# Two-layer graph neural network with edge and node MLPs on 128 graphs

A Trainium2 kernel in raw Bass, and a series of changes to it. Each change is traced through the code, then its result is given.

The kernel processes 128 graphs of 64 nodes as 16 chunks of 512 columns (`NC` and `CH`), in a sequence of blocks in which every engine has its own instruction stream. An early block transposes inputs and adjacency, aggregates neighbours in `bank[3]`, applies the first layer's weights and stores the masked adjacency `adM` to `adM_d` in DRAM. A later block normalises the node features and builds, per edge, a variance from the matmuls in `bank[2]`, `bank[3]` and `bank[6]`, which ends as standard deviations in `sE` and their reciprocals in `rE`. Later blocks form and sum the edge messages, and then run the node network and its layer norm. Many buffers alternate by parity, and explicit semaphores with counted waits order the engines and the DMA transfers.

## The inputs

The reference program's inputs, by name, type and shape:

~~~text
x: float32 [128, 64, 128]
adj: float32 [128, 64, 64]
L0_gnn_W: float32 [128, 128]
L0_gnn_b: float32 [128]
L0_gnn_gamma: float32 [128]
L0_gnn_beta: float32 [128]
L1_gnn_We1: float32 [256, 128]
L1_gnn_be1: float32 [128]
L1_gnn_ge: float32 [128]
L1_gnn_bge: float32 [128]
L1_gnn_We2: float32 [128, 128]
L1_gnn_be2: float32 [128]
L1_gnn_Wn1: float32 [256, 128]
L1_gnn_bn1: float32 [128]
L1_gnn_gn: float32 [128]
L1_gnn_bgn: float32 [128]
L1_gnn_Wn2: float32 [128, 128]
L1_gnn_bn2: float32 [128]
~~~

## The kernel

This version passes the check below. Parts that the changes do not touch are left out, as marked.

~~~python
from contextlib import ExitStack
import numpy as np
import concourse.bass as bass
from concourse import mybir
F32 = mybir.dt.float32
F32R = mybir.dt.float32r
ACT = mybir.ActivationFunctionType
ALU = mybir.AluOpType
AX = mybir.AxisListType
P = 128
NB = 128
N = 64
D = 128
GB = 4
NG = NB // GB
JH = 2
JW = N // JH
Q = P // JW
T = N // Q
GE = JH * GB * T
CH = 512
NC = NB * N // CH
PAIRS = CH // P
EPS0, EPS1 = 1e-3, 1e-5
C_ID, C_OFF, C_OFFE, C_CEN, C_NB, C_BM, C_ROW, C_SEL = 0, 128, 256, 384, 512, 1024, 1032, 1034
C_ALL = C_SEL + T * P
TB = 4
AW = N // TB
R_B, R_A, R_S, R_C = 0, 2 * JW, 2 * JW + 2 * AW, 2 * JW + 2 * AW + 4 * GB
R_END = R_C + 2
CT = 2
CW = CT * GB * D
CK = JH * T // CT
LAG = 4
RING = 8
OPERAND = {c: (c,) for c in range(GB)}
TURN = 7
def constants():
    c = np.zeros((P, C_ALL), np.float32)
    eye = np.eye(P, dtype=np.float32)
    c[:, C_ID:C_ID + P] = eye
    c[:, C_OFF:C_OFF + P] = 1 - eye
    c[:, C_CEN:C_CEN + P] = eye - 1.0 / D
    e = np.arange(P)
    q, jj = e // JW, e % JW
    for jh in range(JH):
        for g in range(GB):
            for t in range(T):
                c[:, C_OFFE + (jh * GB + g) * T + t] = Q * t + q != JW * jh + jj
    for b in range(2):
        for jh in range(JH):
            c[N * b + JW * jh + jj, C_NB + (b * JH + jh) * P + e] = 1
    for part in range(4):
        for g in range(GB):
            c[R_S + GB * part + g, C_BM + 4 * (part % 2) + g] = 1
    for part in range(2):
        c[R_C + part, C_BM + 4 * part:C_BM + 4 * part + GB] = 1
    c[:R_C, C_ROW], c[R_C:, C_ROW + 1] = 1, 1
    sel = c[:, C_SEL:].reshape(P, T, P)
    sel[R_C:R_END] = 1
    for t in range(T):
# ... lines 62 to 74 left out
def build(nc, x, adj, consts, w, out):
    with ExitStack() as ctx:
        def sb(name, shape, dt=F32):
            return ctx.enter_context(nc.sbuf_tensor(name, shape, dt))
        def sem(name):
            return ctx.enter_context(nc.semaphore(name))
        psum = ctx.enter_context(nc.psum_tensor("psum", [P, 8 * 512], F32))
# ... lines 82 to 106 left out
        adM_d = nc.dram_tensor("adM_d", [NC, P, CH], F32, kind="Internal").ap()
        s_d = nc.dram_tensor("s_d", [NG, JH, 2, GB * T, P], F32, kind="Internal").ap()
        x_d = nc.dram_tensor("x_d", [NG, 2 * P, GB * D], F32, kind="Internal").ap()
# ... lines 110 to 113 left out
        with nc.Block() as block:
            @block.sync
            def _(sp):
                n = 0
                for dst, src in ([(cst[:], consts[:, 0:C_SEL]), (big[:, 0:T * P], consts[:, C_SEL:C_ALL]),
                                  (wt["W"][:], w["L0_gnn_W"]), (wt["Wa"][:], w["L1_gnn_We1"][0:D, :]),
                                  (wt["Wb"][:], w["L1_gnn_We1"][D:2 * D, :]), (wt["We2"][:], w["L1_gnn_We2"]),
                                  (wt["Wna"][:], w["L1_gnn_Wn1"][0:D, :]), (wt["Wnb"][:], w["L1_gnn_Wn1"][D:2 * D, :]),
                                  (wt["Wn2"][:], w["L1_gnn_Wn2"]),
                                  (ge_b[:], w["L1_gnn_ge"].partition_broadcast(P)),
                                  (bge_b[:], w["L1_gnn_bge"].partition_broadcast(P)),
                                  (be2_b[:], w["L1_gnn_be2"].partition_broadcast(P))]):
                    sp.dma_start(dst, src).then_inc(w_in, 16)
                    n += 16
                assert n == 16 * 12
            @block.gpsimd
            def _(pool):
                for name, c in col_of.items():
                    pool.dma_start(cols[:, c:c + 1], w[name].unsqueeze(1)).then_inc(c_in, 16)
            @block.tensor
            def _(pe):
                pe.wait_ge(w_in, 192)
                pe.wait_ge(c_in, 128)
                pe.matmul(bank[0][:, 0:2], cst[:, C_CEN:C_CEN + P], cols[:, BE1:BE1 + 2], start=True, stop=True).then_inc(w_psum, 1)
                pe.wait_ge(w_cols, 1)
                pe.matmul(bank[1][:, 0:D], cols[:, BE1C:BE1C + 1].broadcast_to([P, P]), ident, start=True, stop=True).then_inc(w_psum, 1)
                pe.matmul(bank[4][:, 0:D], cols[:, BN1C:BN1C + 1].broadcast_to([P, P]), ident, start=True, stop=True)
                pe.transpose(bank[2][:, 0:D], wt["We2"][:], ident)
                pe.transpose(bank[2][:, D:2 * D], be2_b[:], ident).then_inc(w_psum, 1)
                pe.wait_ge(w_cols, 2)
                pe.matmul(bank[3][:, 0:D], turned[:, 0:D], wt["Wnb"][:], start=True, stop=True, skip_group_check=True)
                pe.matmul(bank[3][:, D:2 * D], turned[:, D:2 * D], wt["Wnb"][:], start=False, stop=True,
                          skip_group_check=True).then_inc(w_psum, 1)
            @block.scalar
            def _(act):
                act.wait_ge(w_in, 192)
                for jh in range(JH):
                    act.copy(pick[jh][0:R_END, :], big[0:R_END, 0:T * P]).then_inc(w_done, 1)
                act.wait_ge(w_row, 6 + 2 * GB)
                act.copy(nodes[1][R_S:R_END, :].rearrange("p (b n) -> p b n", b=TB),
                         big[R_S:R_END, 5400:5400 + GB * D].unsqueeze(1).broadcast_to([R_END - R_S, TB, GB * D]))
            @block.vector
            def _(v):
# ... lines 157 to 162 left out
                for i, name in enumerate(("Wa", "Wb", "Wna", "Wnb")):
                    m = cols[:, MEAN4 + i:MEAN4 + i + 1]
                    v.tensor_reduce(m, wt[name][:], AX.X, ALU.add).then_inc(w_ready, 1)
                    v.wait_ge(w_ready, r + 1)
                    v.tensor_scalar(m, m, 1.0 / D, None, ALU.mult).then_inc(w_ready, 1)
                    v.wait_ge(w_ready, r + 2)
                    v.tensor_scalar(wt[name][:], wt[name][:], m, None, ALU.subtract).then_inc(w_ready, 1)
# ... lines 170 to 179 left out
                be1_g, row_b = big[rows, 4800:4800 + D], big[rows, 4600:4600 + D]
                v.tensor_tensor(be1_g, bank[1][rows, 0:D], ge_b[rows, :], ALU.mult).then_inc(w_row, 1)
                v.wait_ge(w_psum, 4)
                v.tensor_copy(bn1_b[:], bank[4][:, 0:D])
                v.tensor_copy(wt["We2"][:], bank[3][:, 0:D])
                v.tensor_copy(be2_b[:], bank[3][:, D:2 * D])
                v.wait_ge(w_row, 1)
                v.tensor_scalar(be1_g, be1_g, cst[rows, C_ROW + 1:C_ROW + 2], None, ALU.mult).then_inc(w_row, 1)
                v.wait_ge(w_row, 2)
                v.scalar_tensor_tensor(out=row_b, in0=bge_b[rows, :], scalar=cst[rows, C_ROW:C_ROW + 1], in1=be1_g,
                                       op0=ALU.mult, op1=ALU.add).then_inc(w_row, 1)
                v.wait_ge(w_row, 3)
                hi, lo, hi_g = big[rows, 5000:5000 + D], big[rows, 5200:5200 + D], big[rows, 5400:5400 + GB * D]
# ... lines 193 to 197 left out
                for g in range(GB):
                    v.tensor_scalar(hi_g[:, D * g:D * g + D], hi, cst[rows, C_BM + g:C_BM + g + 1], None, ALU.mult).then_inc(w_row, 1)
                v.wait_ge(w_row, 6 + GB)
                for g in range(GB):
                    v.scalar_tensor_tensor(out=hi_g[:, D * g:D * g + D], in0=lo, scalar=cst[rows, C_BM + 4 + g:C_BM + 5 + g],
                                           in1=hi_g[:, D * g:D * g + D], op0=ALU.mult, op1=ALU.add).then_inc(w_row, 1)
                v.wait_ge(w_row, 6 + 2 * GB)
                v.tensor_copy(nodes[0][rows, :].rearrange("p (b n) -> p b n", b=TB),
                              hi_g.unsqueeze(1).broadcast_to([R_END - R_S, TB, GB * D]))
        xin = [hT[:, CH * k:CH * k + CH] for k in range(NC)]
        adin = [big[:, 512 * i:512 + 512 * i] for i in range(4)]
        lin = [rE[:, 256 * k:256 + 256 * k] for k in range(NC)]
        adT = [big[:, 2560 + 512 * i:3072 + 512 * i] for i in range(2)]
        adM = [big[:, 3584 + 512 * i:4096 + 512 * i] for i in range(2)]
        yT = [big[:, 4608 + 512 * i:5120 + 512 * i] for i in range(2)]
        bn = wblk[:, 0:NB * 6]
        sc = Xf
        in0 = [sem(f"in0_{i}") for i in range(2)]
        z0, t_done, xT_done, adT_done, y_done, yT_done, h_done, hT_done, bn_done = map(
            sem, ("z0", "t_done", "xT_done", "adT_done", "y_done", "yT_done", "h_done", "hT_done", "bn_done"))
        adM_out = [sem(f"adM_out{i}") for i in range(2)]
        x_rows = x.rearrange("b n d -> (b n) d")
        t_banks = [(bank[0], bank[1], bank[2]), (bank[5], bank[6], bank[7])]
        with nc.Block() as block:
            @block.sync
            def _(sp):
                sp.wait_ge(z0, 1)
                for k2 in range(NC // 2):
                    p = k2 % 2
                    if k2 >= 2:
                        sp.wait_ge(t_done, 2 * k2 - 2)
                    sp.dma_start(hT[:, 2 * CH * k2:2 * CH * k2 + 2 * CH].rearrange("p (c d) -> p c d", d=D),
                                 x_rows[2 * CH * k2:2 * CH * k2 + 2 * CH, :].rearrange("(c p) d -> p c d", p=P)).then_inc(in0[p], 16)
                    for b2 in range(2):
                        sp.dma_start(big[N * b2:N * b2 + N, 2 * CH * p:2 * CH * p + 2 * CH]
                                     .rearrange("p (c b j) -> p c b j", b=2, j=N)[:, :, b2, :],
                                     adj[16 * k2:16 * k2 + 16].rearrange("(c b) i j -> b i c j", b=2)[b2]).then_inc(in0[p], 16)
                    for k in (2 * k2, 2 * k2 + 1):
                        for jh in range(JH):
                            sp.dma_start(lin[k][:, P * jh:P * jh + P].rearrange("p (q j) -> p q j", q=Q),
                                         adj[8 * k:8 * k + 8].rearrange("g (t q) (h j) -> h (g t) q j", q=Q, h=JH)[jh]).then_inc(in0[p], 16)
            @block.tensor
            def _(pe):
                def turn(k):
                    p = k % 4
                    x_bank, ad_bank, lin_bank = t_banks[k % 2]
                    pe.wait_ge(in0[k // 2 % 2], 112 * (k // 4 + 1))
                    if k >= 2:
                        pe.wait_ge(xT_done, k - 1)
                        pe.wait_ge(adT_done, k - 1)
                    for c in range(4):
                        pe.transpose(x_bank[:, 128 * c:128 * c + 128], xin[k][:, 128 * c:128 * c + 128], ident)
                        pe.transpose(ad_bank[:, 128 * c:128 * c + 128], adin[p][:, 128 * c:128 * c + 128], ident)
                    for jh in range(JH):
                        last = pe.transpose(lin_bank[:, P * jh:P * jh + P], lin[k][:, P * jh:P * jh + P], ident)
                    last.then_inc(t_done, 1)
                def neighbours(k):
                    p = k % 2
                    pe.wait_ge(adT_done, k + 1)
                    if k >= 1:
                        pe.wait_ge(yT_done, k)
                    for c in range(4):
                        last = pe.matmul(bank[3][:, 128 * c:128 * c + 128], xin[k][:, 128 * c:128 * c + 128],
                                         adT[p][:, 128 * c:128 * c + 128], start=True, stop=True)
                    last.then_inc(y_done, 1)
                def product(k):
                    pe.wait_ge(yT_done, k + 1)
                    if k >= 1:
                        pe.wait_ge(hT_done, k)
                    pe.matmul(bank[4][:], wt["W"][:], yT[k % 2], start=True, stop=True).then_inc(h_done, 1)
                for k in range(NC + 2):
                    if k < NC:
                        turn(k)
                    if 1 <= k <= NC:
                        neighbours(k - 1)
                    if k >= 2:
                        product(k - 2)
            @block.scalar
            def _(act):
                for k in range(NC + 2):
                    if k < NC:
                        act.wait_ge(t_done, k + 1)
                        act.copy(x1T[:, CH * k:CH * k + CH], t_banks[k % 2][0][:]).then_inc(xT_done, 1)
                    if 1 <= k <= NC:
                        act.wait_ge(adT_done, k)
                        act.dma_start(adM_d[k - 1], adM[(k - 1) % 2]).then_inc(adM_out[(k - 1) % 2], 16)
                        act.wait_ge(y_done, k)
                        if k >= 3:
                            act.wait_ge(h_done, k - 2)
                        act.copy(yT[(k - 1) % 2], bank[3][:]).then_inc(yT_done, 1)
                    if k >= 2:
                        act.wait_ge(h_done, k - 1)
                        act.activation(hT[:, CH * (k - 2):CH * (k - 1)], bank[4][:], ACT.Identity,
                                       bias=cols[:, B0:B0 + 1]).then_inc(hT_done, 1)
                for p in range(2):
                    act.wait_ge(adM_out[p], 16 * (NC // 2))
            @block.vector
            def _(v):
                for k in range(NC + 2):
                    p = k % 2
                    if k < NC:
                        v.wait_ge(t_done, k + 1)
                        if k >= 2:
                            v.wait_ge(y_done, k - 1)
                            v.wait_ge(adM_out[p], 16 * (k // 2))
                        _, ad_bank, lin_bank = t_banks[p]
                        v.tensor_copy(adT[p], ad_bank[:])
                        v.tensor_tensor(adM[p].rearrange("p (c n) -> p c n", n=P), ad_bank[:].rearrange("p (c n) -> p c n", n=P),
                                        cst[:, C_OFF:C_OFF + P].unsqueeze(1).broadcast_to([P, PAIRS, P]), ALU.mult)
                        v.tensor_tensor(wE[:, 256 * k:256 * k + 256].rearrange("p (c h r) -> p c h r", c=2, h=JH),
                                        lin_bank[:, 0:256].rearrange("p (h c r) -> p c h r", c=2, h=JH),
                                        cst[:, C_OFFE:C_OFFE + P].rearrange("p (h r) -> p h r", h=JH)
                                        .unsqueeze(1).broadcast_to([P, 2, JH, GB * T]), ALU.mult).then_inc(adT_done, 1)
                    if k >= 2:
                        v.wait_ge(hT_done, k - 1)
                        for b in range(8 * (k - 2), 8 * (k - 1)):
                            last = v.bn_stats(bn[:, 6 * b:6 * b + 6], hT[:, N * b:N * b + N])
                        last.then_inc(bn_done, 1)
            @block.gpsimd
            def _(pool):
                pool.memset(big[:, 0:4 * CH], 0.0).then_inc(z0, 1)
        a_dve, a_var, a_sd = map(sem, ("a_dve", "a_var", "a_sd"))
        with nc.Block() as block:
            @block.vector
            def _(v):
                n = 0
                def then(ins):
                    nonlocal n
                    n += 1
                    ins.then_inc(a_dve, 1)
                    v.wait_ge(a_dve, n)
                st = bn.rearrange("p (b s) -> p b s", s=6)
                me, ve, mo, vo = (st[:, :, i] for i in (1, 2, 4, 5))
                mean, var, tmp = big[:, 0:128], big[:, 128:256], big[:, 256:384]
                scale, shift = sc[:, 0:128], sc[:, 128:256]
                then(v.tensor_tensor(mean, me, mo, ALU.add))
                then(v.tensor_tensor(tmp, me, mo, ALU.subtract))
                then(v.tensor_tensor(tmp, tmp, tmp, ALU.mult))
                then(v.tensor_tensor(var, ve, vo, ALU.add))
                then(v.tensor_scalar(var, var, 1.0 / N, None, ALU.mult))
                then(v.tensor_scalar(mean, mean, 0.5, None, ALU.mult))
                v.scalar_tensor_tensor(out=var, in0=tmp, scalar=0.25, in1=var, op0=ALU.mult, op1=ALU.add).then_inc(a_var, 1)
                v.wait_ge(a_sd, 1)
                then(v.reciprocal(scale, tmp))
                then(v.tensor_scalar(scale, scale, cols[:, GAM:GAM + 1], None, ALU.mult))
                then(v.tensor_tensor(tmp, mean, scale, ALU.mult))
                v.tensor_scalar(shift, tmp, -1.0, cols[:, BET:BET + 1], ALU.mult, ALU.add)
            @block.scalar
            def _(act):
                act.wait_ge(a_var, 1)
                act.activation(big[:, 256:384], big[:, 128:256], ACT.Sqrt, bias=cols[:, EPSC:EPSC + 1]).then_inc(a_sd, 1)
        AT = [big[:, 0 + 512 * i:512 + 512 * i] for i in range(2)]
        BT = [big[:, 1024 + 512 * i:1536 + 512 * i] for i in range(2)]
        A2 = [big[:, 2048 + 512 * i:2560 + 512 * i] for i in range(2)]
        B2 = [big[:, 3072 + 512 * i:3584 + 512 * i] for i in range(2)]
        nbs = [big[:, 4096 + 4 * i:4100 + 4 * i] for i in range(2)]
        b2s = [big[:, 4112 + 16 * i:4128 + 16 * i] for i in range(2)]
        sE = hT[:, 0:NG * GE]
        ab_psum, ab_done, nb_psum, nb_done, gram_done, add_done, var_done, sq_done, st_psum, st_hi, st_done = map(
            sem, ("ab_psum", "ab_done", "nb_psum", "nb_done", "gram_done", "add_done", "var_done", "sq_done",
                  "st_psum", "st_hi", "st_done"))
        s_out = [sem(f"s_out{i}") for i in range(2)]
        hm_done, hn_done, silu_done, x1_done = map(sem, ("hm_done", "hn_done", "silu_done", "x1_done"))
        def store_s(sp, k):
            sp.wait_ge(st_done, 2 * k + 2)
            for part, src in enumerate((Xhi[k % 2], Xlo[k % 2])):
                for jh in range(JH):
                    sp.dma_start(s_d[4 * k:4 * k + 4, jh, part].rearrange("c r e -> r c e"),
                                 src[GB * T * jh:GB * T * (jh + 1), :].bitcast(F32).rearrange("p (c e) -> p c e", e=P)
                                 ).then_inc(s_out[k % 2], 16)
        half = lambda k: slice(256 * (k % 2), 256 * (k % 2) + 256)
        with nc.Block() as block:
            @block.gpsimd
            def _(pool):
                pool.memset(wblk[:], 0.0)
            @block.tensor
            def _(pe):
                def ab(k):
                    pe.wait_ge(x1_done, k + 1)
                    if k >= 2:
                        pe.wait_ge(ab_done, 4 * k - 4)
                    a_bank, b_bank = bank[4 * (k % 2)], bank[4 * (k % 2) + 1]
                    pe.matmul(a_bank[:], wt["Wa"][:], x1T[:, CH * k:CH * k + CH], start=True, stop=True)
                    pe.matmul(b_bank[:], wt["Wb"][:], x1T[:, CH * k:CH * k + CH], start=True, stop=True).then_inc(ab_psum, 1)
                def gram(k):
                    p = k % 2
                    pe.wait_ge(ab_done, 4 * k + 4)
                    if k >= 2:
                        pe.wait_ge(var_done, k - 1)
                    for gg in range(2):
                        if gg == 1:
                            if k >= 1:
                                pe.wait_ge(add_done, 2 * k - 1)
                            for c in range(PAIRS):
                                last = pe.matmul(bank[6][:, c:c + 1], B2[p][:, P * c:P * c + P], ones[:, 0:1],
                                                 start=(c == 0), stop=True, skip_group_check=True)
                            last.then_inc(nb_psum, 1)
                        o = bank[2 + p][:, 128 * gg:128 * gg + 128]
                        view = lambda m: m[:, 256 * gg:256 * gg + 256].rearrange("p (g t q) -> p q g t", g=GB, q=Q)
                        for q in range(Q):
                            pe.matmul(o[JW * q:JW * q + JW, :], ones[:, 0:JW],
                                      view(A2[p])[:, q].unsqueeze(1).broadcast_to([P, JH, GB, T]),
                                      start=(gg == 0), stop=False, skip_group_check=True)
                        for jh in range(JH):
                            for g in range(GB):
                                for q in range(Q):
                                    c0 = (jh * GB + g) * T
                                    b0 = 256 * gg + N * g + JW * jh
                                    pe.matmul(o[JW * q:JW * q + JW, c0:c0 + T], BT[p][:, b0:b0 + JW],
                                              view(AT[p])[:, q, g], start=False, stop=True, skip_group_check=True)
                    pe.wait_ge(nb_done, k + 1)
                    for b in range(2):
                        for jh in range(JH):
                            o = bank[6][:, 64:80].rearrange("p (c h d b) -> p h b c d", h=JH, d=2, b=2)[:, jh, b]
                            m = C_NB + (b * JH + jh) * P
                            last = pe.matmul(o, cst[:, m:m + P], nbs[p].rearrange("p (c d) -> p c d", d=2),
                                             start=(b + jh == 0), stop=True, skip_group_check=True)
                    last.then_inc(gram_done, 1)
                def turn(k):
                    pe.wait_ge(sq_done, k + 1)
                    if k >= 1:
                        pe.wait_ge(st_done, k)
                    for c in range(2):
                        last = pe.transpose(bank[7][:, 256 * (k % 2) + P * c:256 * (k % 2) + P * c + P],
                                            sE[:, 256 * k + P * c:256 * k + P * c + P], ident)
                    last.then_inc(st_psum, 1)
                for k in range(NC + 3):
                    if k < NC:
# ... lines 426 to 431 left out
            def _(act):
                def silu(k):
                    h = hT[:, CH * k:CH * k + CH]
                    act.wait_ge(hn_done, k + 1)
                    act.activation(h, h, ACT.Silu).then_inc(silu_done, 1)
                silu(0)
                silu(1)
                for k in range(NC + 4):
                    if k < NC:
                        p = k % 2
                        a_bank, b_bank = bank[4 * p], bank[4 * p + 1]
                        act.wait_ge(ab_psum, k + 1)
                        if k >= 2:
                            act.wait_ge(gram_done, k - 1)
                        act.mul(AT[p], a_bank[:], 2.0).then_inc(ab_done, 1)
                        act.activation(A2[p], a_bank[:], ACT.Square).then_inc(ab_done, 1)
                        act.activation(BT[p], b_bank[:], ACT.Identity, bias=cols[:, BE1C:BE1C + 1]).then_inc(ab_done, 1)
                        act.activation(B2[p], b_bank[:], ACT.Square, bias=cols[:, BE1C:BE1C + 1]).then_inc(ab_done, 1)
                    if 2 <= k <= NC + 1:
                        act.wait_ge(var_done, k - 1)
                        act.activation(sE[:, 256 * (k - 2):256 * (k - 1)], rE[:, 256 * (k - 2):256 * (k - 1)], ACT.Sqrt,
                                       bias=cols[:, EPSC + 1:EPSC + 2]).then_inc(sq_done, 1)
                    if k >= 4:
                        batch = (k - 4) // 2
                        act.wait_ge(st_psum, k - 3)
                        if batch >= 2:
                            act.wait_ge(s_out[batch % 2], 64 * (batch // 2))
                        act.copy(Xhi[batch % 2][:, half(k - 4)], bank[7][:, half(k - 4)]).then_inc(st_hi, 1)
                    if k + 2 < NC:
                        silu(k + 2)
            @block.vector
            def _(v):
                def normalise(k):
                    h = hT[:, CH * k:CH * k + CH].rearrange("p (b n) -> p b n", n=N)
                    nb = CH // N
                    scale, shift = (sc[:, 128 * i + nb * k:128 * i + nb * k + nb].unsqueeze(2).broadcast_to([P, nb, N]) for i in range(2))
                    v.tensor_tensor(h, h, scale, ALU.mult).then_inc(hm_done, 1)
                    v.wait_ge(hm_done, k + 1)
                    v.tensor_tensor(h, h, shift, ALU.add).then_inc(hn_done, 1)
                def add_x(k):
                    c = slice(CH * k, CH * k + CH)
                    v.wait_ge(silu_done, k + 1)
                    v.tensor_tensor(x1T[:, c], x1T[:, c], hT[:, c], ALU.add).then_inc(x1_done, 1)
                for k in range(3):
                    normalise(k)
                add_x(0)
                add_x(1)
                for k in range(NC + 3):
                    if k < NC:
                        c = slice(256 * k, 256 * k + 256)
                        v.wait_ge(nb_psum, k + 1)
                        v.tensor_copy(nbs[k % 2], bank[6][:, 0:PAIRS]).then_inc(nb_done, 1)
                    if k + 2 < NC:
                        add_x(k + 2)
                    if k + 3 < NC:
                        normalise(k + 3)
                    if k >= 3:
                        batch = (k - 3) // 2
                        v.wait_ge(st_hi, k - 2)
                        v.tensor_tensor(Xlo[batch % 2][:, half(k - 3)], bank[7][:, half(k - 3)],
                                        Xhi[batch % 2][:, half(k - 3)].bitcast(F32), ALU.subtract).then_inc(st_done, 1)
                    if k < NC:
                        v.wait_ge(gram_done, k + 1)
                        b2 = bank[6][:, 64:80]
                        v.tensor_copy(b2s[k % 2], b2).then_inc(add_done, 1)
                        v.wait_ge(add_done, 2 * k + 1)
                        v.tensor_tensor(rE[:, c].rearrange("p (c t) -> p c t", t=T),
                                        bank[2 + k % 2][:, 0:256].rearrange("p (c t) -> p c t", t=T),
                                        b2s[k % 2].unsqueeze(2).broadcast_to([P, 2 * JH * GB, T]), ALU.add).then_inc(add_done, 1)
                        v.wait_ge(add_done, 2 * k + 2)
                        v.tensor_scalar(rE[:, c], rE[:, c], 1.0 / D, 0.0, ALU.mult, ALU.max).then_inc(var_done, 1)
                    if 1 <= k <= NC:
                        v.wait_ge(sq_done, k)
                        v.reciprocal(rE[:, 256 * (k - 1):256 * k], sE[:, 256 * (k - 1):256 * k])
            @block.sync
            def _(sp):
                for k in range(NC // 2 - 1):
                    store_s(sp, k)
        gsT = hT
# ... lines 511 to 518 left out
        def chunk(c):
            return c // (CK // JH), CT * (c % (CK // JH))
        with nc.Block() as block:
            @block.sync
            def _(sp):
                def load(g, par):
                    sp.wait_ge(x_lo, g + 1)
                    sp.dma_start(x_d[bass.ds(g, 1)].rearrange("o (p h) n -> (o p) h n", h=2),
                                 X2[par][:].bitcast(F32).rearrange("p (h n) -> p h n", h=2)).then_inc(x_out, 16)
                    for jh in range(JH):
                        if not (isinstance(g, int) and g < 1):
                            sp.wait_ge(h_ready, g * CK + (CK // JH * (jh + 1) - CK))
                        elif jh == 0:
                            sp.wait_ge(s_out[0], 64)
                        for part in range(2):
                            r0 = R_S + 2 * GB * part
                            sp.dma_start(pick[jh][r0:r0 + 2 * GB, :].bitcast(F32),
                                         s_d[bass.ds(g, 1), jh, part].rearrange("o (g t) e -> o g (t e)", g=GB)
                                         .broadcast_to([2, GB, T * P])).then_inc(op_in[jh], 16)
                        if jh == 0:
                            sp.wait_ge(x_out, g * 16 + 16)
                        sp.dma_start(nodes[jh][R_A:R_S, :].bitcast(F32).rearrange("p (b n) -> p b n", b=TB),
                                     x_d[bass.ds(g, 1), 0:P].rearrange("o (b p) n -> (o p) b n", b=TB)).then_inc(op_in[jh], 16)
                        b0 = P + 2 * JW * jh
                        sp.dma_start(nodes[jh][R_B:R_A, :].bitcast(F32).rearrange("p (b n) -> p b n", b=TB),
                                     x_d[bass.ds(g, 1), b0:b0 + 2 * JW].rearrange("o p n -> (o p) n")
                                     .unsqueeze(1).broadcast_to([2 * JW, TB, GB * D])).then_inc(op_in[jh], 16)
                load(0, 0)
                store_s(sp, NC // 2 - 1)
                load(1, 1)
                for p in range(2):
                    sp.wait_ge(s_out[p], 64 * (NC // 4))
                with sp.Fori(0, NG // 2 - 1) as i:
                    load(i * 2 + 2, 0)
                    load(i * 2 + 3, 1)
            LOADS = 4 * 16
            @block.gpsimd
            def _(pool):
                def operand(g):
                    pool.wait_ge(x_psum, g)
                    pool.tensor_copy(x1s[:], x1T[:, bass.ds(g * (GB * N), GB * N)]).then_inc(x1s_ready, 1)
                    pool.wait_ge(x1s_ready, g + 1)
                def split(g, par):
                    pool.wait_ge(xf_ready, g + 1)
                    pool.tensor_tensor(Xlo[par], Xf[:], Xhi[par].bitcast(F32), ALU.subtract).then_inc(x_lo, 1)
                    pool.wait_ge(x_lo, g + 1)
                def weights(g, jh):
                    if not (isinstance(g, int) and g < 1):
                        pool.wait_ge(sum_done, g * CK + (CK // JH * (jh + 1) - CK))
                    half = GB * T * 32
                    for q in range(Q):
                        src = wE[JW * q:JW * q + JW, bass.ds(g * GE + GB * T * jh, GB * T)].rearrange("p (g h t) -> p g h t", g=GB, h=2)
                        whole = wblk[JW * q:JW * q + JW, half * jh:half * jh + half]
                        dst = bass.AP(whole.tensor, whole.offset + 8 * q,
                                      [list(whole.ap[0]), [T * 32, GB], [8 * 32, 2], [33, 8]])
                        pool.tensor_copy(dst, src).then_inc(w_blk, 1)
                        pool.wait_ge(w_blk, g * (2 * Q) + (Q * jh + q + 1))
                def group(g, par, last=False):
                    weights(g, 0)
                    if not last:
                        operand(g + 1)
                        split(g + 1, 1 - par)
                    weights(g, 1)
                operand(0)
                split(0, 0)
                group(0, 0)
                with pool.Fori(0, NG // 2 - 1) as i:
                    group(i * 2 + 1, 1)
                    group(i * 2 + 2, 0)
                group(NG - 1, 1, last=True)
            @block.tensor
            def _(pe):
# ... lines 591 to 630 left out
                def turn(g):
# ... lines 632 to 636 left out
                    ins.then_inc(gsT_psum, 1)
                def group(g, par, first=False, last=False):
                    for c in range(CK):
                        gather(g, c)
# ... lines 641 to 660 left out
            def _(v):
                def group(g, par, half):
                    for c in range(CK):
                        jh, t0 = chunk(c)
                        k = g * CK + c
                        v.wait_ge(h_ready, k + 1)
                        if not (isinstance(k, int) and k < RING):
                            v.wait_ge(sum_done, k - (RING - 1))
                        r = rE[:, bass.ds(g * GE + GB * T * jh, GB * T)].rearrange("p (g t) -> p t g", t=T)[:, t0:t0 + CT, :]
                        v.tensor_tensor(z[c % RING].rearrange("p (t g f) -> p t g f", g=GB, f=D),
                                        hbuf[c % 2].rearrange("p (t g f) -> p t g f", g=GB, f=D),
                                        r.unsqueeze(3).broadcast_to([P, CT, GB, D]), ALU.mult).then_inc(z_ready, 1)
                steps(v, NG, group, 2, 0)
            @block.scalar
            def _(act):
# ... lines 676 to 686 left out
                def operand(g, par):
# ... lines 688 to 695 left out
                    act.copy(Xhi[par], psX[:]).then_inc(xf_ready, 1)
                def group(g, par, first=False, last=False):
                    for c in range(CK):
                        act.wait_ge(z_ready, g * CK + (c + 1))
# ... lines 700 to 720 left out
        with nc.Block() as block:
            @block.sync
            def _(sp):
                for k in range(NC):
                    if k >= 4:
                        sp.wait_ge(n_psum, k - 3)
                    sp.dma_start(adm[k % 4], adM_d[k]).then_inc(ad_in[k % 4], 16)
            @block.tensor
            def _(pe):
                for k in range(NC):
                    pe.wait_ge(ad_in[k % 4], 16 * (k // 4 + 1))
                    if k >= 2:
                        pe.wait_ge(n_done, k - 1)
                    for c in range(PAIRS):
                        o = bank[k % 2][:, P * c:P * c + P]
                        at = slice(CH * k + P * c, CH * k + P * c + P)
                        pe.matmul(o, x1T[:, at], wt["Wna"][:], start=(c == 0), stop=False, skip_group_check=True)
                        pe.matmul(o, hT[:, at], wt["We2"][:], start=False, stop=False, skip_group_check=True)
                        last = pe.matmul(o, adm[k % 4][:, P * c:P * c + P], be2_b[:], start=False, stop=True, skip_group_check=True)
                    last.then_inc(n_psum, 1)
            @block.vector
            def _(v):
                for k in range(NC):
                    v.wait_ge(n_psum, k + 1)
                    v.tensor_tensor(hc[:, CH * k:CH * k + CH].rearrange("p (c d) -> p c d", d=D),
                                    bank[k % 2][:].rearrange("p (c d) -> p c d", d=D),
                                    bn1_b[:].unsqueeze(1).broadcast_to([P, PAIRS, D]), ALU.add).then_inc(n_done, 1)
                    v.wait_ge(n_done, k + 1)
                    for c in range(PAIRS * k, PAIRS * k + PAIRS):
                        last = v.bn_stats(stats[:, 6 * c:6 * c + 6], hc[:, D * c:D * c + D])
                last.then_inc(ln_step, 1)
                v.wait_ge(ln_step, 1)
                me, ve, mo, vo = (stats.rearrange("p (b s) -> p b s", s=6)[:, :, i] for i in (1, 2, 4, 5))
                v.tensor_tensor(lnt, me, mo, ALU.subtract)
                v.tensor_tensor(lnv, ve, vo, ALU.add).then_inc(ln_step, 1)
                v.wait_ge(ln_step, 2)
                v.tensor_tensor(lnt, lnt, lnt, ALU.mult)
                v.tensor_scalar(lnv, lnv, 1.0 / D, None, ALU.mult).then_inc(ln_step, 1)
                v.wait_ge(ln_step, 3)
                v.scalar_tensor_tensor(out=lnv, in0=lnt, scalar=0.25, in1=lnv, op0=ALU.mult, op1=ALU.add).then_inc(ln_var, 1)
                v.wait_ge(ln_sd, 1)
                v.reciprocal(lnr, lnt)
            @block.scalar
            def _(act):
                act.wait_ge(ln_var, 1)
                act.activation(lnt, lnv, ACT.Sqrt, bias=cols[:, EPSC + 1:EPSC + 2]).then_inc(ln_sd, 1)
# ... lines 767 to 783 left out
        with nc.Block() as block:
            @block.vector
            def _(v):
                def body(k, p, h, stage):
                    if stage(0):
                        after(v, a_psum, k - 1)
                        r = lnr[:, bass.ds(k * PAIRS, PAIRS)].unsqueeze(2).broadcast_to([P, PAIRS, D])
                        v.tensor_tensor(hs[p].rearrange("p (c d) -> p c d", d=D),
                                        hc[:, bass.ds(k * CH, CH)].rearrange("p (c d) -> p c d", d=D), r, ALU.mult).then_inc(hs_done, 1)
                    if stage(2):
                        v.wait_ge(o_psum, k - 1)
                        after(v, t_psum, k - 3)
                        v.scalar_tensor_tensor(out=oT[p], in0=o_bank[p][:], scalar=cols[:, BN2:BN2 + 1],
                                               in1=x1T[:, bass.ds((k - 2) * CH, CH)], op0=ALU.add, op1=ALU.add).then_inc(oT_done, 1)
                rounds(v, body)
            @block.tensor
            def _(pe):
                def body(k, p, h, stage):
                    o = 1 - p
                    if stage(0):
                        pe.wait_ge(hs_done, k + 1)
                        after(pe, g2_done, k - 1)
                        for c in range(PAIRS):
                            last = pe.transpose(a_bank[p][:, P * c:P * c + P], hs[p][:, P * c:P * c + P], ident)
                        last.then_inc(a_psum, 1)
                    if stage(1):
                        pe.wait_ge(g2_done, k)
                        after(pe, oT_done, k - 2)
                        pe.matmul(o_bank[o][:], wt["Wn2"][:], g2[o], start=True, stop=True).then_inc(o_psum, 1)
                    if stage(3):
                        pe.wait_ge(oT_done, k - 2)
                        after(pe, ob_done, k - 4)
                        for c in range(PAIRS):
                            last = pe.transpose(t_bank[o][:, P * c:P * c + P], oT[o][:, P * c:P * c + P], ident)
                        last.then_inc(t_psum, 1)
                rounds(pe, body)
            @block.scalar
            def _(act):
                def body(k, p, h, stage):
                    o = 1 - p
                    if stage(0):
                        act.wait_ge(a_psum, k + 1)
                        after(act, o_psum, k - 1)
                        act.activation(g2[p], a_bank[p][:], ACT.Gelu, scale=cols[:, GN:GN + 1],
                                       bias=cols[:, BGN:BGN + 1]).then_inc(g2_done, 1)
                    if stage(3):
                        act.wait_ge(t_psum, k - 2)
                        after(act, o_out[o], (h - 2 if p == 0 else h - 1) * 16)
                        act.copy(ob[o], t_bank[o][:]).then_inc(ob_done, 1)
                rounds(act, body)
            @block.sync
            def _(sp):
                def body(k, p, h, stage):
                    if stage(3):
                        sp.wait_ge(ob_done, k - 2)
                        sp.dma_start(out_rows[bass.ds((k - 3) * CH, CH), :].rearrange("(c p) d -> p c d", p=P),
                                     ob[1 - p].rearrange("p (c d) -> p c d", d=D)).then_inc(o_out[1 - p], 16)
                rounds(sp, body)
                for p in range(2):
                    sp.wait_ge(o_out[p], 16 * (NC // 2))
NAMES = ["L0_gnn_W", "L0_gnn_b", "L0_gnn_gamma", "L0_gnn_beta", "L1_gnn_We1", "L1_gnn_be1", "L1_gnn_ge", "L1_gnn_bge",
         "L1_gnn_We2", "L1_gnn_be2", "L1_gnn_Wn1", "L1_gnn_bn1", "L1_gnn_gn", "L1_gnn_bgn", "L1_gnn_Wn2", "L1_gnn_bn2"]
def kernel(**inputs):
# ... lines 847 to 851 left out
    ap = {n: nc.dram_tensor(n, a.shape, mybir.dt.from_np(a.dtype), kind="ExternalInput").ap() for n, a in arrays.items()}
    out = nc.dram_tensor("out", (NB, N, D), F32, kind="ExternalOutput").ap()
# ... lines 854 to 857 left out
~~~

## The check

Each version is built for the chip and then run in the instruction-level simulator with its race detector on. The run must end, and the outputs must be finite and agree with the reference within bounds. A version can fail by a data race (a PSUM bank conflict among them), a semaphore race, a deadlock, NaN or inf, wrong values, a read of memory that it has not written, or a refusal by the build. The simulator fills memory that was never written with NaN and refuses most reads of bytes that still belong to an earlier tile.

## Change 1, to the kernel above

~~~diff
--- before.py
+++ after.py
@@ -213,9 +213,8 @@
         bn = wblk[:, 0:NB * 6]
         sc = Xf
         in0 = [sem(f"in0_{i}") for i in range(2)]
-        z0, t_done, xT_done, adT_done, y_done, yT_done, h_done, hT_done, bn_done = map(
-            sem, ("z0", "t_done", "xT_done", "adT_done", "y_done", "yT_done", "h_done", "hT_done", "bn_done"))
-        adM_out = [sem(f"adM_out{i}") for i in range(2)]
+        z0, t_done, xT_done, adT_done, y_done, yT_done, h_done, hT_done, bn_done, adM_out = map(
+            sem, ("z0", "t_done", "xT_done", "adT_done", "y_done", "yT_done", "h_done", "hT_done", "bn_done", "adM_out"))
         x_rows = x.rearrange("b n d -> (b n) d")
         t_banks = [(bank[0], bank[1], bank[2]), (bank[5], bank[6], bank[7])]
         with nc.Block() as block:
@@ -280,7 +279,7 @@
                         act.copy(x1T[:, CH * k:CH * k + CH], t_banks[k % 2][0][:]).then_inc(xT_done, 1)
                     if 1 <= k <= NC:
                         act.wait_ge(adT_done, k)
-                        act.dma_start(adM_d[k - 1], adM[(k - 1) % 2]).then_inc(adM_out[(k - 1) % 2], 16)
+                        act.dma_start(adM_d[k - 1], adM[(k - 1) % 2]).then_inc(adM_out, 16)
                         act.wait_ge(y_done, k)
                         if k >= 3:
                             act.wait_ge(h_done, k - 2)
@@ -289,8 +288,7 @@
                         act.wait_ge(h_done, k - 1)
                         act.activation(hT[:, CH * (k - 2):CH * (k - 1)], bank[4][:], ACT.Identity,
                                        bias=cols[:, B0:B0 + 1]).then_inc(hT_done, 1)
-                for p in range(2):
-                    act.wait_ge(adM_out[p], 16 * (NC // 2))
+                act.wait_ge(adM_out, 16 * NC)
             @block.vector
             def _(v):
                 for k in range(NC + 2):
@@ -299,7 +297,7 @@
                         v.wait_ge(t_done, k + 1)
                         if k >= 2:
                             v.wait_ge(y_done, k - 1)
-                            v.wait_ge(adM_out[p], 16 * (k // 2))
+                            v.wait_ge(adM_out, 16 * (k - 1))
                         _, ad_bank, lin_bank = t_banks[p]
                         v.tensor_copy(adT[p], ad_bank[:])
                         v.tensor_tensor(adM[p].rearrange("p (c n) -> p c n", n=P), ad_bank[:].rearrange("p (c n) -> p c n", n=P),
~~~

The two semaphores of `adM_out`, one for each `adM` buffer, become a single semaphore that every store to `adM_d` increments, and the waits are recounted. Two things are to be checked: whether the vector engine's `16 * (k - 1)` can be reached only when the store that reads `adM[p]` has finished, and whether the final `16 * NC` covers every store before the block ends.

The scalar engine issues store `k - 1` with `act.dma_start(adM_d[k - 1], adM[(k - 1) % 2]).then_inc(adM_out, 16)` after `act.wait_ge(adT_done, k)`, and its stream has no wait on `adM_out` between two stores. The vector engine raises `adT_done` to 2 in its round 1, before it waits on `adM_out` at all. Store 0 from `adM[0]` and store 1 from `adM[1]` can therefore be in flight together.

In round 2 the vector engine waits for 16 and then overwrites `adM[0]`. Each store adds its 16 in single steps from separate DMA engines. The Trainium skill's page "DMA: Bandwidth & Descriptors" states that two DMAs in flight on one semaphore can fill each other's count. Ten steps of store 0 and six of store 1 make 16 while store 0 still reads `adM[0]`. The wait does not identify its store, and on a chip `adM_d[0]` can receive round 2's data.

The final wait asks for `16 * NC`, which is 256. Sixteen stores of 16 supply exactly 256, so that wait does cover every store.

Verdict: it fails with a semaphore race.

Result: the version failed with a semaphore race.

~~~text
SemaphoreRace: DVE (I-743) waits for semaphore $118 adM_out >= 16, which can be met by Activation (I-592) (incremented it to 16) and also by Activation (I-598) (incremented it to 32): on hardware the wait may pass after either.
~~~

## Change 2, to the kernel above

~~~diff
--- before.py
+++ after.py
@@ -213,9 +213,8 @@
         bn = wblk[:, 0:NB * 6]
         sc = Xf
         in0 = [sem(f"in0_{i}") for i in range(2)]
-        z0, t_done, xT_done, adT_done, y_done, yT_done, h_done, hT_done, bn_done = map(
-            sem, ("z0", "t_done", "xT_done", "adT_done", "y_done", "yT_done", "h_done", "hT_done", "bn_done"))
-        adM_out = [sem(f"adM_out{i}") for i in range(2)]
+        z0, t_done, xT_done, adT_done, y_done, yT_done, h_done, hT_done, bn_done, adM_out = map(
+            sem, ("z0", "t_done", "xT_done", "adT_done", "y_done", "yT_done", "h_done", "hT_done", "bn_done", "adM_out"))
         x_rows = x.rearrange("b n d -> (b n) d")
         t_banks = [(bank[0], bank[1], bank[2]), (bank[5], bank[6], bank[7])]
         with nc.Block() as block:
@@ -279,8 +278,6 @@
                         act.wait_ge(t_done, k + 1)
                         act.copy(x1T[:, CH * k:CH * k + CH], t_banks[k % 2][0][:]).then_inc(xT_done, 1)
                     if 1 <= k <= NC:
-                        act.wait_ge(adT_done, k)
-                        act.dma_start(adM_d[k - 1], adM[(k - 1) % 2]).then_inc(adM_out[(k - 1) % 2], 16)
                         act.wait_ge(y_done, k)
                         if k >= 3:
                             act.wait_ge(h_done, k - 2)
@@ -289,8 +286,6 @@
                         act.wait_ge(h_done, k - 1)
                         act.activation(hT[:, CH * (k - 2):CH * (k - 1)], bank[4][:], ACT.Identity,
                                        bias=cols[:, B0:B0 + 1]).then_inc(hT_done, 1)
-                for p in range(2):
-                    act.wait_ge(adM_out[p], 16 * (NC // 2))
             @block.vector
             def _(v):
                 for k in range(NC + 2):
@@ -299,7 +294,7 @@
                         v.wait_ge(t_done, k + 1)
                         if k >= 2:
                             v.wait_ge(y_done, k - 1)
-                            v.wait_ge(adM_out[p], 16 * (k // 2))
+                            v.wait_ge(adM_out, 16 * (k - 1))
                         _, ad_bank, lin_bank = t_banks[p]
                         v.tensor_copy(adT[p], ad_bank[:])
                         v.tensor_tensor(adM[p].rearrange("p (c n) -> p c n", n=P), ad_bank[:].rearrange("p (c n) -> p c n", n=P),
@@ -316,6 +311,12 @@
             @block.gpsimd
             def _(pool):
                 pool.memset(big[:, 0:4 * CH], 0.0).then_inc(z0, 1)
+                for k in range(NC):
+                    pool.wait_ge(adT_done, k + 1)
+                    if k >= 1:
+                        pool.wait_ge(adM_out, 16 * k)
+                    pool.dma_start(adM_d[k], adM[k % 2]).then_inc(adM_out, 16)
+                pool.wait_ge(adM_out, 16 * NC)
         a_dve, a_var, a_sd = map(sem, ("a_dve", "a_var", "a_sd"))
         with nc.Block() as block:
             @block.vector
~~~

The stores of `adM` to `adM_d` move from the scalar queue to the gpsimd queue, with a single `adM_out` semaphore and a wait before each later store. Two things are to be checked: whether the scalar engine's remaining waits order its copies without `adT_done`, and whether `adM_out` at `16 * (k - 1)` means that the store reading `adM[p]` has finished.

In round `k` the scalar engine copies `t_banks[k % 2][0]` after `act.wait_ge(t_done, k + 1)`. It copies `bank[3]` into `yT[(k - 1) % 2]` after `act.wait_ge(y_done, k)` and, from round 3, `act.wait_ge(h_done, k - 2)`, which follows `product(k - 3)`, the earlier reader of that buffer. None of its instructions touches `adT` or `adM`, and `y_done` at `k` comes from `neighbours(k - 1)`, which itself waits for `adT_done` at `k`. The removed wait guarded only the store, which now stands behind `pool.wait_ge(adT_done, k + 1)`.

The gpsimd queue issues store `k` only after `pool.wait_ge(adM_out, 16 * k)`, so one store at most is in flight. In vector round `k`, the count `16 * (k - 1)` needs stores 0 to `k - 2` complete. Store `k - 1` cannot contribute, because it is not issued below that count. Store `k - 2` is the one that reads `adM[p]`.

Those stores need `adT_done` only up to `k - 1`, raised in rounds 0 to `k - 2`, so the wait is reachable. The last wait, 256, covers all sixteen stores.

Verdict: it passes the check.

Result: the version passed the check.

## Change 3, to the kernel above

~~~diff
--- before.py
+++ after.py
@@ -22,7 +22,7 @@
 NC = NB * N // CH
 PAIRS = CH // P
 EPS0, EPS1 = 1e-3, 1e-5
-C_ID, C_OFF, C_OFFE, C_CEN, C_NB, C_BM, C_ROW, C_SEL = 0, 128, 256, 384, 512, 1024, 1032, 1034
+C_ID, C_OFF, C_OFFE, C_CEN, C_JJ, C_BM, C_ROW, C_SEL = 0, 128, 256, 384, 512, 544, 552, 554
 C_ALL = C_SEL + T * P
 TB = 4
 AW = N // TB
@@ -47,9 +47,7 @@
         for g in range(GB):
             for t in range(T):
                 c[:, C_OFFE + (jh * GB + g) * T + t] = Q * t + q != JW * jh + jj
-    for b in range(2):
-        for jh in range(JH):
-            c[N * b + JW * jh + jj, C_NB + (b * JH + jh) * P + e] = 1
+    c[e, C_JJ + jj] = 1
     for part in range(4):
         for g in range(GB):
             c[R_S + GB * part + g, C_BM + 4 * (part % 2) + g] = 1
@@ -350,11 +348,11 @@
         BT = [big[:, 1024 + 512 * i:1536 + 512 * i] for i in range(2)]
         A2 = [big[:, 2048 + 512 * i:2560 + 512 * i] for i in range(2)]
         B2 = [big[:, 3072 + 512 * i:3584 + 512 * i] for i in range(2)]
-        nbs = [big[:, 4096 + 4 * i:4100 + 4 * i] for i in range(2)]
+        own = big[:, 4608:4608 + CH]
         b2s = [big[:, 4112 + 16 * i:4128 + 16 * i] for i in range(2)]
         sE = hT[:, 0:NG * GE]
-        ab_psum, ab_done, nb_psum, nb_done, gram_done, add_done, var_done, sq_done, st_psum, st_hi, st_done = map(
-            sem, ("ab_psum", "ab_done", "nb_psum", "nb_done", "gram_done", "add_done", "var_done", "sq_done",
+        ab_psum, ab_done, nb_psum, jj_done, nb_done, gram_done, add_done, var_done, sq_done, st_psum, st_hi, st_done = map(
+            sem, ("ab_psum", "ab_done", "nb_psum", "jj_done", "nb_done", "gram_done", "add_done", "var_done", "sq_done",
                   "st_psum", "st_hi", "st_done"))
         s_out = [sem(f"s_out{i}") for i in range(2)]
         hm_done, hn_done, silu_done, x1_done = map(sem, ("hm_done", "hn_done", "silu_done", "x1_done"))
@@ -382,16 +380,16 @@
                 def gram(k):
                     p = k % 2
                     pe.wait_ge(ab_done, 4 * k + 4)
+                    if k >= 1:
+                        pe.wait_ge(jj_done, k)
+                    for gg in range(2):
+                        last = pe.matmul(bank[6][:, 256 * gg:256 * gg + 256], ones[:],
+                                         B2[p][:, 256 * gg:256 * gg + 256].rearrange("p (g h j) -> p h g j", g=GB, h=JH),
+                                         start=(gg == 0), stop=True, skip_group_check=True)
+                    last.then_inc(nb_psum, 1)
                     if k >= 2:
                         pe.wait_ge(var_done, k - 1)
                     for gg in range(2):
-                        if gg == 1:
-                            if k >= 1:
-                                pe.wait_ge(add_done, 2 * k - 1)
-                            for c in range(PAIRS):
-                                last = pe.matmul(bank[6][:, c:c + 1], B2[p][:, P * c:P * c + P], ones[:, 0:1],
-                                                 start=(c == 0), stop=True, skip_group_check=True)
-                            last.then_inc(nb_psum, 1)
                         o = bank[2 + p][:, 128 * gg:128 * gg + 128]
                         view = lambda m: m[:, 256 * gg:256 * gg + 256].rearrange("p (g t q) -> p q g t", g=GB, q=Q)
                         for q in range(Q):
@@ -403,15 +401,8 @@
                                 for q in range(Q):
                                     c0 = (jh * GB + g) * T
                                     b0 = 256 * gg + N * g + JW * jh
-                                    pe.matmul(o[JW * q:JW * q + JW, c0:c0 + T], BT[p][:, b0:b0 + JW],
+                                    last = pe.matmul(o[JW * q:JW * q + JW, c0:c0 + T], BT[p][:, b0:b0 + JW],
                                               view(AT[p])[:, q, g], start=False, stop=True, skip_group_check=True)
-                    pe.wait_ge(nb_done, k + 1)
-                    for b in range(2):
-                        for jh in range(JH):
-                            o = bank[6][:, 64:80].rearrange("p (c h d b) -> p h b c d", h=JH, d=2, b=2)[:, jh, b]
-                            m = C_NB + (b * JH + jh) * P
-                            last = pe.matmul(o, cst[:, m:m + P], nbs[p].rearrange("p (c d) -> p c d", d=2),
-                                             start=(b + jh == 0), stop=True, skip_group_check=True)
                     last.then_inc(gram_done, 1)
                 def turn(k):
                     pe.wait_ge(sq_done, k + 1)
@@ -442,7 +433,7 @@
                         a_bank, b_bank = bank[4 * p], bank[4 * p + 1]
                         act.wait_ge(ab_psum, k + 1)
                         if k >= 2:
-                            act.wait_ge(gram_done, k - 1)
+                            act.wait_ge(nb_psum, k - 1)
                         act.mul(AT[p], a_bank[:], 2.0).then_inc(ab_done, 1)
                         act.activation(A2[p], a_bank[:], ACT.Square).then_inc(ab_done, 1)
                         act.activation(BT[p], b_bank[:], ACT.Identity, bias=cols[:, BE1C:BE1C + 1]).then_inc(ab_done, 1)
@@ -480,7 +471,10 @@
                     if k < NC:
                         c = slice(256 * k, 256 * k + 256)
                         v.wait_ge(nb_psum, k + 1)
-                        v.tensor_copy(nbs[k % 2], bank[6][:, 0:PAIRS]).then_inc(nb_done, 1)
+                        v.tensor_tensor(own.rearrange("p (c j) -> p c j", j=JW), bank[6][:].rearrange("p (c j) -> p c j", j=JW),
+                                        cst[:, C_JJ:C_JJ + JW].unsqueeze(1).broadcast_to([P, CH // JW, JW]), ALU.mult).then_inc(jj_done, 1)
+                        v.wait_ge(jj_done, k + 1)
+                        v.tensor_reduce(b2s[k % 2], own.rearrange("p (c j) -> p c j", j=JW), AX.X, ALU.add).then_inc(nb_done, 1)
                     if k + 2 < NC:
                         add_x(k + 2)
                     if k + 3 < NC:
@@ -492,13 +486,11 @@
                                         Xhi[batch % 2][:, half(k - 3)].bitcast(F32), ALU.subtract).then_inc(st_done, 1)
                     if k < NC:
                         v.wait_ge(gram_done, k + 1)
-                        b2 = bank[6][:, 64:80]
-                        v.tensor_copy(b2s[k % 2], b2).then_inc(add_done, 1)
-                        v.wait_ge(add_done, 2 * k + 1)
+                        v.wait_ge(nb_done, k + 1)
                         v.tensor_tensor(rE[:, c].rearrange("p (c t) -> p c t", t=T),
                                         bank[2 + k % 2][:, 0:256].rearrange("p (c t) -> p c t", t=T),
                                         b2s[k % 2].unsqueeze(2).broadcast_to([P, 2 * JH * GB, T]), ALU.add).then_inc(add_done, 1)
-                        v.wait_ge(add_done, 2 * k + 2)
+                        v.wait_ge(add_done, k + 1)
                         v.tensor_scalar(rE[:, c], rE[:, c], 1.0 / D, 0.0, ALU.mult, ALU.max).then_inc(var_done, 1)
                     if 1 <= k <= NC:
                         v.wait_ge(sq_done, k)
~~~

The squared-norm term now comes from a `ones` matmul into `bank[6]`, masked by `C_JJ` and reduced into `b2s`, and the scalar engine's wait on `gram_done` becomes one on `nb_psum`. Two things are to be checked: whether the columns of `b2s` follow the order of `rE`, and whether `nb_psum` at `k - 1` means that all reads of `AT[p]`, `A2[p]`, `BT[p]` and `B2[p]` are finished.

The `ones` matmuls move `B2[p]` in the order `p h g j`, so column `256 * gg` + 128h + 32g + j of `bank[6]` holds, on every partition, one node's squared norm. The mask at `C_JJ` keeps j equal to the partition modulo 32, and the reduction leaves column 8gg + 4h + g of `b2s`. The sum into `rE` reads `bank[2 + k % 2]` in groups of 16 columns, filled at `128 * gg` plus `(jh * GB + g) * T`. That gives the same group index, with node 32jh + p mod 32 on partition p.

`nb_psum` at `k - 1` comes from `gram(k - 2)` and covers only `B2[p]`; `A2`, `AT` and `BT` are read later in that call. The scalar engine also waits for `ab_psum` at `k + 1`, from `ab(k)`. `ab(k)` waits for `add_x(k)`, which vector round `k - 2` runs only after `nb_psum` reaches `k - 1`. The kernel above holds the same dependency and ends, and the call order is not changed, so on the in-order tensor queue `ab(k)` follows the whole call `gram(k - 2)`. Matmuls complete in program order (the Trainium skill, "TensorE: Matmul & The Clock Gate"), so all four buffers are free. In `bank[6]`, `pe.wait_ge(jj_done, k)` holds the next `ones` matmuls until the masked read of the previous round has finished.

Verdict: it passes the check.

Result: the version passed the check.

## Change 4, on top of change 3

~~~diff
--- before.py
+++ after.py
@@ -433,7 +433,7 @@
                         a_bank, b_bank = bank[4 * p], bank[4 * p + 1]
                         act.wait_ge(ab_psum, k + 1)
                         if k >= 2:
-                            act.wait_ge(nb_psum, k - 1)
+                            act.wait_ge(gram_done, k - 1)
                         act.mul(AT[p], a_bank[:], 2.0).then_inc(ab_done, 1)
                         act.activation(A2[p], a_bank[:], ACT.Square).then_inc(ab_done, 1)
                         act.activation(BT[p], b_bank[:], ACT.Identity, bias=cols[:, BE1C:BE1C + 1]).then_inc(ab_done, 1)
~~~

Before the scalar engine rewrites `AT[p]`, `A2[p]`, `BT[p]` and `B2[p]`, it now waits on `gram_done` instead of `nb_psum`. Two things are to be checked: whether `gram_done` at `k - 1` follows the last matmul that reads those buffers two rounds earlier, and whether the tensor engine can reach that increment without waiting on the scalar engine's round `k`.

`gram(k - 2)` attaches `gram_done` to `last`, its final matmul on `BT` and `AT`. The `ones` matmuls on `B2` and the `A2` matmuls come earlier in the same call, and matmuls start and complete in program order on the tensor engine. Each call increments once, so `k - 1` is the increment of `gram(k - 2)`, whose parity is also `p`. At that count every read of the four buffers has ended.

`gram(k - 2)` waits for `ab_done` at 4k - 4, `jj_done` at k - 2 and `var_done` at k - 3. The scalar engine adds four to `ab_done` per round, so 4k - 4 is complete after round k - 2. The other two come from vector rounds k - 3 and k - 4, which need the scalar engine only through its round k - 2.

`ab(k)` cannot stand ahead of `gram(k - 2)`: it waits for `add_x(k)`, which follows `nb_psum` at k - 1. The call order, `ab` and `turn` are those of the kernel, which ends with this same scalar wait, so no earlier call needs round `k`.

Verdict: it passes the check.

Result: the version passed the check.

## Change 5, to the kernel above

~~~diff
--- before.py
+++ after.py
@@ -498,7 +498,7 @@
                         v.tensor_tensor(rE[:, c].rearrange("p (c t) -> p c t", t=T),
                                         bank[2 + k % 2][:, 0:256].rearrange("p (c t) -> p c t", t=T),
                                         b2s[k % 2].unsqueeze(2).broadcast_to([P, 2 * JH * GB, T]), ALU.add).then_inc(add_done, 1)
-                        v.wait_ge(add_done, 2 * k + 2)
+                        v.wait_ge(add_done, k + 1)
                         v.tensor_scalar(rE[:, c], rE[:, c], 1.0 / D, 0.0, ALU.mult, ALU.max).then_inc(var_done, 1)
                     if 1 <= k <= NC:
                         v.wait_ge(sq_done, k)
~~~

The vector engine's wait between the `tensor_tensor` that writes `rE` and the `tensor_scalar` that updates it goes from `2 * k + 2` to `k + 1` on `add_done`. Two things are to be checked: whether `add_done` at `k + 1` means that this round's `tensor_tensor` has finished, and whether `var_done` still tells the scalar engine that `rE` is final.

In round `k` of this kernel `add_done` rises twice: `v.tensor_copy(b2s[k % 2], b2)` brings it to 2k + 1, and the `tensor_tensor` that writes `rE[:, c]` brings it to 2k + 2. The new wait asks for `k + 1`, which never exceeds 2k + 1, and `v.wait_ge(add_done, 2 * k + 1)` has already established that count before the sum starts. In round 0 both waits ask for 1, while the sum's own increment makes 2.

So `tensor_scalar` reads `rE[:, 0:256]` with no semaphore ordering it after the write. The Trainium skill's page "VectorE: DVE Perf Modes" states that the pipeline flush between two vector instructions does not make a read after write safe, and that the tail just written can be read stale. Such columns still hold the adjacency that `lin[0]` received in an earlier block. This is a data race from the first round.

`var_done` still rises once per round, on `tensor_scalar`, so the scalar engine's `act.wait_ge(var_done, k - 1)` still follows that instruction. But `ACT.Sqrt` takes the unsynchronised values.

Verdict: it fails with a data race.

Result: the version failed with a data race.

~~~text
RaceCondition: Single-core race (core 0)
READ(rE) without proper synchronization with prior op WRITE(rE) which is DVE instruction #239, but this READ is only synchronized with DVE instructions through #238.
Prior Instruction I-2730 : DVE TensorTensor wait:S[add_done]>=1 out=[dt.float32@rE_set:[[4096, 128], [1, 256]]] in=[dt.float32@psum_set+1024:[[4096, 128], [1, 256]], dt.float32@big_set+4112:[[8192, 128], [1, 16], [0, 16]]] op=AluOpType.add  update:S[add_done]++1
[cut]
~~~
